# A change to a kernel

A Trainium2 kernel in raw Bass. Each change is traced through the code before it is run; then its result is given, and at the end why.

## The kernel

This version passes the check below. Parts that the changes do not touch are left out, as marked.

~~~python
from contextlib import ExitStack
import concourse.bass as bass
from concourse import mybir
F32 = mybir.dt.float32
F32R = mybir.dt.float32r
ALU = mybir.AluOpType
ACT = mybir.ActivationFunctionType
P = 128
GT = 4
LN_EPS = 1e-5
NORM_EPS = 1e-12
BANK = 512
def build(nc, x, xT, W1q, b1q, W2qT_b, W1k, b1k, W2kT_b, W1v, b1v, W2v, b2v, ln_w, ln_b,
          gamma, beta, mu, scale, w1, b1, w2, b2, out):
    B, T, D = x.shape
    _, E, S = mu.shape
    H = w1.shape[2]
    ES = E * S
    KB = D // P
    SB = ES // P
    TILES = B * T // P
    GROUPS = TILES // GT
    GB = GROUPS // B
    TB = TILES // B
    GTOK = GT * P
    assert D == 256 and ES == 256 and GTOK == BANK and KB == 2 and SB == 2 and H == 64
# ... lines 27 to 31 left out
    with top:
        def sb(name, shape, dt=F32, ctx=top):
            return ctx.enter_context(nc.sbuf_tensor(name, shape, dt))
        def sem(name, ctx=top):
            return ctx.enter_context(nc.semaphore(name))
        bank = [top.enter_context(nc.psum_tensor(f"bank{i}", [P, BANK], F32)) for i in range(8)]
        x1_all = sb("x1_all", [P, TILES, D])
        r2_all = sb("r2_all", [P, TILES])
        ident = sb("ident", [P, P])
        g_rows = sb("g_rows", [P, D])
        b_rows = sb("b_rows", [P, D])
        mu_hi = sb("mu_hi", [P, KB, ES], F32R)
        mu_lo = sb("mu_lo", [P, KB, ES], F32R)
# ... lines 45 to 51 left out
        xnT_ps = bank[0:2]
# ... lines 53 to 96 left out
        z_ready = sem("z_ready")
        out_ps = bank[6:8]
# ... lines 99 to 113 left out
        def add_out(dve, a, c):
# ... lines 115 to 118 left out
            z = x1_all[:, bass.ds(n, 1), :].rearrange("p o d -> p (o d)")
            nc.vector.scalar_tensor_tensor(out=z, in0=out_tile(c), scalar=rs_o[:, c:c + 1], in1=z,
                                           op0=ALU.mult, op1=ALU.add).then_inc(z_ready, 1)
        def z_summed(dve, a, r):
            dve.wait_ge(r2_ready, a + 1)
            dve.wait_ge(z_ready, GT * a + 2 * r + 2 + GT)
        def z_statistics(a, p, r):
            nc.vector.bn_stats(st_z[:, p, r, :], x1_all[:, bass.ds(GT * a + 2 * r, 2), :].rearrange(
                "p t d -> p d t")).then_inc(z_stats, 1)
        def invert_o(pool, a, r):
            pool.wait_ge(o_ve, 2 * a + r + 1)
            pair = slice(2 * r, 2 * r + 2)
# ... lines 131 to 144 left out
        def apply_z(act, a, p, tiles):
            act.wait_ge(z_shift, a + 1)
            for t in tiles:
                xt = x1_all[:, bass.ds(GT * a + t, 1), :].rearrange("p o d -> p (o d)")
# ... lines 149 to 153 left out
        def invert_x1(pool, a, p):
# ... lines 155 to 161 left out
            pool.tensor_tensor(r2_all[:, bass.ds(GT * a, GT)], ve_x1[:, :], minus_half[:, :], ALU.pow
                               ).then_inc(r2_ready, 1)
        def scale_tokens(k, q):
            for t in range(GT):
                tile = GT * k + t
                nc.vector.scalar_tensor_tensor(
                    out=xn[q][:, t, 0:D], in0=x1_all[:, bass.ds(tile, 1), :].rearrange("p o d -> p (o d)"),
                    scalar=r2_all[:, bass.ds(tile, 1)], in1=g_rows[:, :],
# ... lines 170 to 187 left out
        def turn_xn(pe, k, q):
            pe.wait_ge(xn_ready, k + 1)
            if not (isinstance(k, int) and k == 0):
                pe.wait_ge(xnT_split, KB * k)
            for kb in range(KB):
                for t in range(GT):
                    last = nc.tensor.transpose(xnT_ps[kb][:, t * P:(t + 1) * P],
                                               xn[q][:, t, kb * P:(kb + 1) * P], ident[:, :])
# ... lines 196 to 205 left out
        with ExitStack() as attn:
# ... lines 207 to 211 left out
            staged = x1_all[:, TILES - 16:TILES, :].rearrange("p t d -> p (t d)")
# ... lines 213 to 247 left out
            mu_in = asb("mu_in", [P, KB, ES])
            mu_unit = asb("mu_unit", [P, KB, ES])
            mu_sq = mu_unit
            mu_n2 = asb("mu_n2", [P, SB])
            mu_inv = asb("mu_inv", [P, SB])
            mu_fac = asb("mu_fac", [P, SB])
            mu_diag = asb("mu_diag", [P, SB, P])
# ... lines 255 to 324 left out
            CB = TB - 1
            PB = TB - 2
            scores_ps, state_ps = bank[4], bank[5]
            m_ps, ku_ps = (scores_ps, state_ps), bank[3]
# ... lines 329 to 336 left out
            def job_bank(j, job):
                return bank[(JOBS * j + job) % 4]
            def run_groups(body, engine, after_first):
# ... lines 340 to 342 left out
                with engine.Fori(0, B - 1) as b:
                    for i in range(2, GB + 2):
                        body(GB * b + i, i % GB, b + (i - 1) // GB)
                for i in range(2, GB):
                    body(GB * (B - 1) + i, i, B - 1, more=i < GB - 1)
                body(GROUPS, 0, B - 1, project=False)
            block = attn.enter_context(nc.Block())
            @block.sync
            def _(sp):
                def load_x(g):
                    sp.dma_start(x1_all[:, bass.ds(g * GT, GT), :], x_t[:, bass.ds(g * GT, GT), :]).then_inc(x_loaded, 16)
                def load_xT(g):
                    sp.dma_start(xT_in[:, :, :], xT_t[:, :, bass.ds(g * GTOK, GTOK)]).then_inc(xT_loaded, 16)
                def load_weight(n, w):
                    sp.dma_start(w_in[:, n, :, :], w.rearrange("(k p) n -> p k n", p=P)).then_inc(weight_loaded[n], 16)
                load_weight(WK1, W1k)
                for kb in range(KB):
                    sp.dma_start(xT_in[:, kb, :], xT_t[:, kb, 0:GTOK]).then_inc(first_loaded[kb], 16)
                sp.dma_start(w2k_in[:, :, :], W2kT_b.rearrange("(k p) n -> p k n", p=P)).then_inc(fold_loaded, 16)
                sp.dma_start(w2q_in[:, :, :], W2qT_b.rearrange("(k p) n -> p k n", p=P)).then_inc(fold_loaded, 16)
# ... lines 363 to 365 left out
                for src, tile in ((b2v, b2v_rows), (ln_b, lnb_rows), (ln_w, lnw_rows)):
                    sp.dma_start(tile[:, :], src.partition_broadcast(P)).then_inc(rows_loaded, 16)
                load_x(0)
                for src, tile in ((gamma, g_rows), (beta, b_rows), (scale, scale_col)):
                    sp.dma_start(tile[:, :], src.partition_broadcast(P)).then_inc(moe_loaded, 16)
                sp.dma_start(mu_in[:, :, :], mu.rearrange("(k p) e s -> p k (e s)", p=P)).then_inc(moe_loaded, 16)
                sp.dma_start(b2_row[:, :], b2).then_inc(moe_loaded, 16)
                sp.dma_start(b1_row[:, :], b1.rearrange("(r two) h -> r (two h)", two=2)).then_inc(moe_loaded, 16)
                sp.wait_ge(w_split, 4)
                sp.wait_ge(m_done, 1)
                sp.wait_ge(ku_done, 1)
                with sp.Fori(1, GROUPS) as g:
                    sp.wait_ge(x_split, KB * g)
                    load_xT(g)
                    sp.wait_ge(xb_ready, 2 * g)
                    load_x(g)
            @block.gpsimd
            def _(pool):
                pool.memset(ident[:, :], 0.0)
# ... lines 385 to 392 left out
                pool.affine_select(out=ident[:, :], in_=ident[:, :], compare_op=ALU.not_equal, fill=1.0,
# ... lines 394 to 401 left out
                def add_ln_b(g):
                    pool.wait_ge(x_loaded, 16 * (g + 1))
                    if isinstance(g, int) and g == 0:
                        pool.wait_ge(rows_loaded, 16 * 3)
                    for r in range(2):
                        xp = x1_all[:, bass.ds(g * GT + 2 * r, 2), :]
# ... lines 408 to 413 left out
                def split_ktok(g, m):
                    pool.wait_ge(ktok_rounded, 2 * g + m + 1)
                    pair = slice(2 * m, 2 * m + 2)
                    pool.tensor_tensor(ktok_lo[:, pair, :], k_tok[:, pair, 0:D], ktok_hi[:, pair, :].bitcast(F32),
                                       ALU.subtract).then_inc(ktok_split, 1)
                def split_v(g, m):
                    pool.wait_ge(v_rounded, 2 * g + m + 1)
                    pair = slice(2 * m, 2 * m + 2)
# ... lines 422 to 452 left out
                def invert_mu_norms():
                    pool.wait_ge(mu_floored, 1)
                    pool.tensor_tensor(mu_inv[:, :], mu_n2[:, :], minus_half[:, 0:SB], ALU.pow).then_inc(mu_rs, 1)
                run_groups(body, pool, invert_mu_norms)
            @block.scalar
            def _(act):
# ... lines 459 to 464 left out
                def round_x(g):
                    first = isinstance(g, int) and g == 0
# ... lines 467 to 484 left out
                def round_ktok(g):
                    if not (isinstance(g, int) and g == 0):
# ... lines 487 to 489 left out
                    for m in range(2):
                        pair = slice(2 * m, 2 * m + 2)
# ... lines 492 to 495 left out
                def preload(ba, i):
                    act.wait_ge(carried, CB * ba + i - 1)
                    act.wait_ge(z_ready, TB * ba + i + 2 - i % 2)
                    nc.scalar.copy(out_tile(i % GT), out_tile((i - 1) % GT)).then_inc(preloaded, 1)
                def round_v(g, m):
                    act.wait_ge(v_biased, 2 * g + m + 1)
                    pair = slice(2 * m, 2 * m + 2)
# ... lines 503 to 518 left out
                def body(g, j, ba, attend=True, project=True, settle=True, more=True):
# ... lines 520 to 538 left out
                    def follow(c):
                        i = GT * ja + c
                        if i + 1 < TB:
                            round_state(ba, i + 1)
                        if i + 2 < TB:
# ... lines 544 to 582 left out
            def _(pe):
# ... lines 584 to 607 left out
                def hidden(g, j, n, m):
                    first = isinstance(g, int) and g == 0
# ... lines 610 to 627 left out
                    cols = slice(m * P, (m + 1) * P)
# ... lines 629 to 644 left out
                def mark_out():
                    for ps in out_ps:
                        last = nc.tensor.matmul(ps[:, :], ident[:, :], causal[:, :, :].rearrange("p c n -> p (c n)"),
                                                start=True, stop=True)
                    last.then_inc(out_marked, 1)
                def project_k(g, j, t):
                    pe.wait_ge(h_rounded, 6 * g + t + 3)
                    if isinstance(g, int) and g == 0:
                        pe.wait_ge(m_split, KB)
                    toks = slice(t * P, (t + 1) * P)
                    for kb in range(KB):
                        last = split3(job_bank(j, K2[t])[:, 0:KC], (h_hi[:, K_SLOT, kb, toks], h_lo[:, K_SLOT, kb, toks]),
                                      (m_hi[:, kb, :], m_lo[:, kb, :]), kb == 0, kb == KB - 1)
                    last.then_inc(k_done, 1)
                def project_v(g, j, m):
                    if isinstance(g, int) and g == 0:
# ... lines 661 to 664 left out
                    for half in range(2):
                        toks = slice((2 * m + half) * P, (2 * m + half + 1) * P)
                        for kb in range(KB):
                            last = split3(job_bank(j, V2[m])[:, half * D:(half + 1) * D],
                                          (h_hi[:, V_SLOT, kb, toks], h_lo[:, V_SLOT, kb, toks]),
                                          (w_hi[:, WV2, kb, :], w_lo[:, WV2, kb, :]), kb == 0, kb == KB - 1)
                    last.then_inc(v_done, 1)
                def turn_k(g, j, m):
                    pe.wait_ge(k_biased, GT * g + GT)
                    for t in range(GT):
                        last = nc.tensor.transpose(job_bank(j, KT[m])[:, t * P:(t + 1) * P],
                                                   k_tok[:, t, m * P:(m + 1) * P], ident[:, :])
                    last.then_inc(kT_done, 1)
                def scores(a, chunks):
                    if chunks[0] == 0:
                        if not (isinstance(a, int) and a == 0):
# ... lines 681 to 683 left out
                    for c in chunks:
                        toks = slice(c * P, (c + 1) * P)
                        for kb in range(KB):
                            last = nc.tensor.matmul(scores_ps[:, toks], kT[:, kb, toks], hq[:, kb, toks],
# ... lines 688 to 690 left out
                def read_state(ba, i, c, p, stop, hi=state_hi, lo=state_lo):
# ... lines 692 to 694 left out
                    toks = slice(c * P, (c + 1) * P)
                    for kb in range(KB):
                        last = split3(out_tile(c), (h_hi[:, p, kb, toks], h_lo[:, p, kb, toks]),
# ... lines 698 to 706 left out
                def update_state(a, c, first):
# ... lines 708 to 710 left out
                    for kb in range(KB):
                        for n, (w, r) in enumerate(((ktok_hi, v_hi), (ktok_hi, v_lo), (ktok_lo, v_hi))):
# ... lines 713 to 725 left out
                def chunk(a, ja, ba, c, p):
                    i = GT * ja + c
                    if 0 < i < TB - 1:
                        pe.wait_ge(preloaded, PB * ba + i)
                    if i == 0:
                        pe.wait_ge(z_ready, GT * a + 2)
# ... lines 732 to 739 left out
                    if i < TB - 1:
# ... lines 741 to 770 left out
                def turn_biases():
                    pe.wait_ge(bias_loaded, 16 * 3)
                    nc.tensor.transpose(scores_ps[:, 0:3 * KB], bias_rows[:, :], ident[0:3 * KB, 0:3 * KB]
                                        ).then_inc(bias_turned, 1)
                    pe.wait_ge(bias_ready, 1)
                def turn_moe_biases():
                    nc.tensor.transpose(scores_ps[:, 0:PAIRS], b1_row[:, :], ident[0:PAIRS, 0:PAIRS])
                    for kb in range(KB):
                        last = nc.tensor.transpose(scores_ps[:, (1 + kb) * E:(2 + kb) * E],
                                                   b2_row[:, kb * P:(kb + 1) * P], ident[0:E, 0:E])
                    last.then_inc(moe_turned, 1)
                def spread_mu_factors():
                    pe.wait_ge(mu_spread, SB)
                    for sblk in range(SB):
# ... lines 785 to 787 left out
                def sum_mu_squares():
                    pe.wait_ge(mu_squared, 1)
                    pe.wait_ge(ku_ready, 1)
                    for sblk in range(SB):
# ... lines 792 to 846 left out
            def _(dve):
                nc.vector.memset(rs_o[:, :], 0.0).then_inc(z_ready, GT)
# ... lines 849 to 884 left out
                def bias_k(g, j, t):
                    dve.wait_ge(k_done, GT * g + t + 1)
                    if isinstance(g, int) and g == 0:
# ... lines 888 to 894 left out
                def bias_v(g, j, m):
                    if isinstance(g, int) and g == 0:
# ... lines 897 to 917 left out
                def floor_mu():
                    dve.wait_ge(mu_summed, 1)
                    nc.vector.tensor_scalar(mu_n2[:, :], state_ps[:, 0:SB], NORM_EPS ** 2, None, ALU.max
                                            ).then_inc(mu_floored, 1)
                def mu_factors():
# ... lines 923 to 929 left out
                    for sblk in range(SB):
                        nc.vector.tensor_scalar(mu_diag[:, sblk, :], ident[:, :], mu_fac[:, sblk:sblk + 1], None,
                                                ALU.mult).then_inc(mu_spread, 1)
                def mu_units():
                    dve.wait_ge(mu_rows, 1)
                    nc.vector.tensor_tensor(mu_unit[:, :, :], mu_in[:, :, :],
                                            state_ps[:, 0:ES].unsqueeze(1).to_broadcast([P, KB, ES]),
# ... lines 937 to 942 left out
                def body(g, j, ba, attend=True, project=True, settle=True, more=True):
                    a, ja = g - 1, (j - 1) % GB
                    p = ja % 2
                    def follow(c):
                        i = GT * ja + c + 1
                        if i < TB:
# ... lines 949 to 964 left out
                    if attend:
                        follow(0)
                    split_h(g, j, WQ1, 1)
                    if attend:
                        if settle:
                            shift_z(dve, a - 1, 1 - p)
                        pair_statistics(dve, a, 0)
                        follow(1)
                        weight_out(a, 0)
                        weight_out(a, 1)
                        add_out(dve, a, 0)
                        add_out(dve, a, 1)
                        z_summed(dve, a, 0)
                    bias_k(g, j, 0)
                    bias_k(g, j, 1)
                    if attend:
                        follow(2)
                        z_statistics(a, p, 0)
                    bias_k(g, j, 2)
                    bias_k(g, j, 3)
                    if not more:
                        dve.wait_ge(hv_split, 2 * GROUPS)
                        scale_tokens(1, 1)
                    if attend:
                        follow(3)
                        pair_statistics(dve, a, 1)
                    bias_v(g, j, 0)
                    if attend:
                        weight_out(a, 2)
                        weight_out(a, 3)
                    bias_v(g, j, 1)
                    if attend:
                        add_out(dve, a, 2)
                        add_out(dve, a, 3)
                        z_summed(dve, a, 1)
                    split_gamma(g)
                    if attend:
                        z_statistics(a, p, 1)
                        z_deviation(dve, a, p)
                    else:
                        floor_mu()
                def last_body(a, ba):
                    ja, p = (GB - 1), (GB - 1) % 2
                    def tail_state(c):
                        split_state(ba, GT * ja + c, tail_hi[c], tail_lo[c])
                    floor_norms(dve, 0, 0)
                    tail_state(1)
                    mask_scores(a)
                    shift_z(dve, a - 1, 1 - p)
                    tail_state(2)
                    split_masked(a)
                    split_xnT(dve, 0, 0)
                    tail_state(3)
                    scale_tokens(2, 2)
                split_weight(WK1)
                split_first_x()
                dve.wait_ge(masks_ready, 1)
                spread_b2k()
                split_weight(WQ1)
                split_weight(WV1)
                split_weight(WV2)
                body(0, 0, 0, attend=False)
                mu_factors()
                body(1, 1, 0, settle=False)
                with dve.Fori(0, B - 1) as b:
                    for i in range(2, GB + 2):
                        body(GB * b + i, i % GB, b + (i - 1) // GB)
                for i in range(2, GB - 1):
                    body(GB * (B - 1) + i, i, B - 1)
                dve.wait_ge(x1_ready, 3 * GT + 2 * GT)
                dve.wait_ge(r2_ready, 3 + 2)
                dve.wait_ge(moe_loaded, 16 * 6)
                dve.wait_ge(x_split, KB * GROUPS)
                body(GROUPS - 1, GB - 1, B - 1, more=False)
                dve.wait_ge(v_split, 2 * GROUPS)
                last_body(GROUPS - 1, B - 1)
                dve.wait_ge(shift_ready, 1)
                dve.wait_ge(mu_ready, 1)
        with ExitStack() as moe:
            def msb(name, shape, dt=F32):
# ... lines 1045 to 1057 stand in the diff
            w1_sb = msb("w1_sb", [P, KB, E, H])
            w1_loaded = msem("w1_loaded")
            w2_loaded = msem("w2_loaded")
# ... lines 1061 to 1075 stand in the diff
            hs_block = [hs.rearrange("p r (b e s) -> p r b e s", b=B, e=2)[w * H:(w + 1) * H, :, :, w, :]
                        for w in range(2)]
            hs_blank = [hs.rearrange("p r (b e s) -> p r b e s", b=B, e=2)[w * H:(w + 1) * H, :, :, 1 - w, :]
                        for w in range(2)]
            hs_blanked = msem("hs_blanked")
            soT = slot_inT
            so = w1_sb[:, :, :, :].rearrange("p k (b e) (s h) -> p (k b) (e s h)", b=2, s=1
                                             ).rearrange("p b (s d) -> p b s d", s=SB)
            hs_done = msem("hs_done")
            hs_biased = msem("hs_biased")
            hs_ready = msem("hs_ready")
            soT_done = msem("soT_done")
            soT_ready = msem("soT_ready")
            so_ps = [bank[n] for n in (6, 7, 2, 3)]
            so_done = msem("so_done")
            so_ready = msem("so_ready")
            y = xn
            st_y = msb("st_y", [P, 2, 2, 6])
            ve_y = msb("ve_y", [P, 2, GT])
            rs_y = msb("rs_y", [P, 2, GT])
            nm_y = msb("nm_y", [P, 2, GT])
            mixed = msem("mixed")
            y_summed = msem("y_summed")
            mix_scaled = msem("mix_scaled")
            y_added = msem("y_added")
            y_stats = msem("y_stats")
            y_ve = msem("y_ve")
            y_rs = msem("y_rs")
            y_shift = msem("y_shift")
            y_normed = msem("y_normed")
            stored = [msem(f"stored{q}") for q in range(GB)]
            mix_ps = [bank[0:4], bank[4:8]]
            SUMMED = GT - 1
            LAST = GROUPS - 1
            last_normed = msem("last_normed")
            block = moe.enter_context(nc.Block())
            @block.sync
            def _(sp):
# ... lines 1114 to 1123 stand in the diff
                for pair in range(2):
                    at = GT * LAST + 2 * pair
                    sp.wait_ge(last_normed, 2 * pair + 2)
                    sp.dma_start(out_t[:, at:at + 2, :], y[LAST % GB][:, 2 * pair:2 * pair + 2, 0:D]
                                 ).then_inc(stored[LAST % GB], 16)
                for q in range(GB):
# ... lines 1130 to 1136 stand in the diff
                    pool.memset(xn[q][:, :, D:D + 1], 1.0).then_inc(ones_set, 1)
                def route(b, last, first=False):
                    for q in range(GB):
                        if not (last and q == GB - 1):
                            invert_norms(pool, GB * b + q + 1, (q + 1) % GB, minus_half[:, :])
                        if first and q == 1:
                            invert_z(pool, GROUPS - 1, 1)
                            invert_x1(pool, GROUPS - 1, 1)
                        if not (last and q >= GB - 3):
                            add_beta(pool, GB * b + q + 3, (q + 3) % GB)
                invert_o(pool, GROUPS - 1, 0)
                invert_o(pool, GROUPS - 1, 1)
                add_beta(pool, 2, 2)
                route(0, last=False, first=True)
                with pool.Fori(1, B - 1) as b:
# ... lines 1152 to 1157 stand in the diff
                    pool.wait_ge(mix_scaled, k + 1)
                    yk = y[k % GB][:, SUMMED, 0:D]
                    pool.tensor_tensor(yk, yk, x1_all[:, GT * k + SUMMED, :], ALU.add).then_inc(y_added, 1)
                def invert_deviation(k):
                    pool.wait_ge(y_ve, k + 1)
                    pool.tensor_tensor(rs_y[:, k % 2, :], ve_y[:, k % 2, :], minus_half[:, :], ALU.pow
                                       ).then_inc(y_rs, 1)
                def invert_pair_deviation(pair):
                    pool.wait_ge(y_normed, GT * (LAST - 1))
                    pool.wait_ge(y_ve, LAST + pair + 1)
                    tiles = slice(2 * pair, 2 * pair + 2)
                    pool.tensor_tensor(rs_y[:, LAST % 2, tiles], ve_y[:, LAST % 2, tiles], minus_half[:, 0:2], ALU.pow
                                       ).then_inc(y_rs, 1)
                for k in range(LAST):
                    add_residual(k)
                    invert_deviation(k)
                for pair in range(2):
                    invert_pair_deviation(pair)
            @block.scalar
            def _(act):
# ... lines 1178 to 1183 stand in the diff
                                         accum_out=rsum[:, bass.ds(TB * b + t, 1)]).then_inc(e_ready, 1)
                def step(b, t, last):
                    exps(b, t)
                    k, q = GB * b + t // GT + 1, (t // GT + 1) % GB
                    if not (last and q == 0):
                        if t % GT == 0:
                            norms(act, k, q, (0, 1))
                        if t % GT == 1:
                            round_xnT(act, k, q)
                        if t % GT == 2:
                            norms(act, k, q, (2, 3))
                def route(b, last, first=False):
                    for t in range(LEAD, TB + (0 if last else LEAD)):
                        step(b, t, last)
                        if first and t >= TB - GT:
                            if t < TB:
                                apply_z(act, GROUPS - 1, 1, (t - TB + GT,))
                    for s in range(SB):
                        act.wait_ge(slot_in_turned, SB * b + s + 1)
                        nc.scalar.copy(slot_inT[:, :, bass.ds(b, 1), s * P:(s + 1) * P],
                                       fold_ps[s][:, 0:KB * P].rearrange("p (k o n) -> p k o n", k=KB, o=1)
                                       ).then_inc(slot_inT_ready, 1)
                for t in range(LEAD):
                    step(0, t, last=False)
                route(0, last=False, first=True)
                with act.Fori(1, B - 1) as b:
                    route(b, last=False)
                route(B - 1, last=True)
                for half in range(2):
                    act.wait_ge(hs_biased, 2 * half + 2)
                    act.wait_ge(hs_blanked, 2)
                    pairs = slice(half * PAIRS // 2, (half + 1) * PAIRS // 2)
                    nc.scalar.activation(hs[:, pairs, :], hs[:, pairs, :], ACT.Gelu).then_inc(hs_ready, 1)
                for n in range(4):
                    act.wait_ge(so_done, n + 1)
                    nc.scalar.copy(so[:, n, :, :], so_ps[n][:, :].rearrange("p (s d) -> p s d", s=SB)
                                   ).then_inc(so_ready, 1)
                def scale_mix(k):
                    if k >= GB:
                        act.wait_ge(stored[k % GB], 16 * (k // GB))
                    act.wait_ge(mixed, GT * k + SUMMED + 1)
                    tile = GT * k + SUMMED
                    nc.scalar.activation(y[k % GB][:, SUMMED, 0:D], mix_ps[k % 2][SUMMED][:, 0:D], ACT.Copy,
                                         scale=rinv[:, tile:tile + 1]).then_inc(mix_scaled, 1)
                def norm_y(k):
                    act.wait_ge(y_shift, k + 1)
                    for t in range(GT):
                        yt = y[k % GB][:, t, 0:D]
                        nc.scalar.activation(yt, yt, ACT.Identity, scale=rs_y[:, k % 2, t:t + 1],
                                             bias=nm_y[:, k % 2, t:t + 1]).then_inc(y_normed, 1)
                act.wait_ge(rinv_ready, B)
                for k in range(LAST):
                    scale_mix(k)
                    if k > 0:
                        norm_y(k - 1)
                norm_y(LAST - 1)
            @block.tensor
            def _(pe):
                def logits(b, t):
                    q = t // GT % GB
                    toks = slice((t % GT) * P, (t % GT + 1) * P)
                    if t % GT == 0:
                        pe.wait_ge(xnT_split, KB * (GB * b + t // GT + 1))
                    pe.wait_ge(e_ready, TB * b + t + 1)
                    ps = log_ps[t % 2][:, 0:ES]
                    for kb in range(KB):
                        hi, lo = xnT_hi[q % 2][:, kb, toks], xnT_lo[q % 2][:, kb, toks]
                        nc.tensor.matmul(ps, hi, mu_hi[:, kb, :], start=(kb == 0), stop=False)
                        nc.tensor.matmul(ps, hi, mu_lo[:, kb, :], start=False, stop=False)
                        last = nc.tensor.matmul(ps, lo, mu_hi[:, kb, :], start=False, stop=(kb == KB - 1))
                    last.then_inc(logits_done, 1)
# ... lines 1255 to 1267 stand in the diff
                        last = nc.tensor.matmul(fold_ps[s][:, 0:D + 1], e_tok[:, t % 4, s * P:(s + 1) * P],
                                                xn[q][:, t % GT, :], start=(t == 0), stop=(t == TB - 1))
                    last.then_inc(tile_folded, 1)
                def lead(b, t, last):
                    logits(b, t)
                    k, q = GB * b + t // GT + 1, (t // GT + 1) % GB
                    if t % GT == 1 and not (last and q == 0):
                        turn_xn(pe, k, q)
                def route(b, last):
                    for t in range(TB):
                        if t < TB - 1 and not (last and t + LEAD >= TB):
                            lead(b, t + LEAD, last)
                        fold(b, t)
                    if not last:
                        lead(b, TB - 1 + LEAD, last)
                    for s in range(SB):
                        pe.wait_ge(slot_in_ready, SB * b + s + 1)
                        for db in range(KB):
                            done = nc.tensor.transpose(fold_ps[s][:, db * P:(db + 1) * P],
                                                       slot_in[:, s, db * P:(db + 1) * P], ident[:, :])
                        done.then_inc(slot_in_turned, 1)
                for t in range(LEAD):
                    lead(0, t, last=False)
                pe.wait_ge(ones_set, GB)
                with pe.Fori(0, B - 1) as b:
                    route(b, last=False)
                route(B - 1, last=True)
                pe.wait_ge(w1_loaded, 16 * KB)
                for r in range(PAIRS):
                    pe.wait_ge(slot_inT_ready, SB * B + 1 + r // 4)
                    ps = bank[2 + r // 4][:, (r % 4) * P:(r % 4 + 1) * P]
                    for kb in range(KB):
                        last = nc.tensor.matmul(ps, w1_sb[:, kb, 2 * r:2 * r + 2, :].rearrange("p e h -> p (e h)"),
                                                slot_inT[:, kb, :, 2 * r * S:(2 * r + 2) * S],
                                                start=(kb == 0), stop=(kb == KB - 1))
                    if r % 4 == 3:
                        last.then_inc(hs_done, 1)
                pe.wait_ge(w2_loaded, 32)
                for half in range(2):
                    pe.wait_ge(hs_ready, half + 1)
                    for db in range(KB):
                        ps = bank[(4, 0)[db] + half]
                        for r in range(4 * half, 4 * half + 4):
                            last = nc.tensor.matmul(ps[:, (r % 4) * P:(r % 4 + 1) * P],
                                                    w2_sb[:, r, db * P:(db + 1) * P], hs[:, r, :],
                                                    start=True, stop=True)
                        last.then_inc(soT_done, 1)
                for n in range(B):
                    pe.wait_ge(soT_ready, 3 * B + n + 1)
                    for s in range(SB):
                        for db in range(KB):
                            at = s * D + db * P
# ... lines 1320 to 1326 stand in the diff
                            pe.wait_ge(so_ready, t + 1)
                        if k > 1 and t < SUMMED:
# ... lines 1329 to 1351 stand in the diff
                        if first and t == 4:
                            z_summed(dve, a, 1)
                            z_statistics(a, p, 1)
                        if first and t == 6:
                            z_deviation(dve, a, p)
                        if first and t == 9:
                            shift_z(dve, a, p)
                        if t == TB - 1:
                            normalise_slots(b)
                        if t % GT == 1 and not (last and q == GB - 1):
                            floor_norms(dve, k + 1, (q + 1) % GB)
                        if t % GT == 2 and not (last and q >= GB - 3):
                            dve.wait_ge(tile_folded, GT * k + 4 * GT)
                            scale_tokens(k + 3, (q + 3) % GB)
                        if t % GT == 3 and not (last and q >= GB - 2):
                            split_xnT(dve, k + 2, (q + 2) % GB)
                def normalise_slots(b):
                    dve.wait_ge(tile_folded, TB * b + 2 * TB)
                    for s in range(SB):
                        nc.vector.reciprocal(colinv[:, s:s + 1], fold_ps[s][:, D:D + 1]).then_inc(colinv_ready, 1)
                    for s in range(SB):
                        dve.wait_ge(colinv_ready, SB * b + s + 1)
                        nc.vector.tensor_scalar(slot_in[:, s, :], fold_ps[s][:, 0:D], colinv[:, s:s + 1], None,
                                                ALU.mult).then_inc(slot_in_ready, 1)
                    nc.vector.reciprocal(rinv[:, bass.ds(TB * b, TB)], rsum[:, bass.ds(TB * b, TB)]
                                         ).then_inc(rinv_ready, 1)
                def finish_out(a):
                    pair_statistics(dve, a, 0)
                    weight_out(a, 0)
                    weight_out(a, 1)
                    add_out(dve, a, 0)
                    add_out(dve, a, 1)
                    pair_statistics(dve, a, 1)
                    weight_out(a, 2)
                    weight_out(a, 3)
                    add_out(dve, a, 2)
                    add_out(dve, a, 3)
                finish_out(GROUPS - 1)
                split_xnT(dve, 1, 1)
                dve.wait_ge(x1_ready, TILES - GT + 2 * GT)
                dve.wait_ge(r2_ready, GROUPS - 1 + 2)
                route(0, last=False, first=True)
                with dve.Fori(1, B - 1) as b:
                    route(b, last=False)
                dve.wait_ge(x1_ready, TILES + 2 * GT)
                dve.wait_ge(r2_ready, GROUPS + 2)
                route(B - 1, last=True)
                for half in range(2):
                    dve.wait_ge(hs_done, half + 1)
                    pairs = slice(half * PAIRS // 2, (half + 1) * PAIRS // 2)
                    for w in range(2):
                        rows = slice(w * H, (w + 1) * H)
                        ps = bank[2 + half][rows, :].rearrange("p (r b e s) -> p r b e s", b=B, e=2, s=S)
                        nc.vector.tensor_tensor(hs_block[w][:, pairs, :, :], ps[:, :, :, w, :],
                                                b1T[rows, pairs].unsqueeze(2).unsqueeze(3).to_broadcast(
                                                    [H, PAIRS // 2, B, S]), ALU.add).then_inc(hs_biased, 1)
                for half in range(2):
                    for db in range(KB):
                        dve.wait_ge(soT_done, KB * half + db + 1)
                        eh = slice(half * E // 2, (half + 1) * E // 2)
                        for n in range(B):
                            nc.vector.tensor_tensor(
                                soT[:, db, n, half * P:(half + 1) * P].rearrange("p (r e s) -> p r e s", e=2, s=S),
                                bank[(4, 0)[db] + half][:, :].rearrange("p (r n e s) -> p r n e s", n=B, e=2, s=S
                                                                        )[:, :, n, :, :],
                                b2T[:, db, eh].rearrange("p (r e) -> p r e", e=2).unsqueeze(3
                                    ).to_broadcast([P, PAIRS // 2, 2, S]), ALU.add).then_inc(soT_ready, 1)
                def sum_y(k, tiles=range(SUMMED)):
                    if k >= GB:
                        dve.wait_ge(stored[k % GB], 16 * (k // GB))
                    for t in tiles:
                        tile = GT * k + t
                        dve.wait_ge(mixed, tile + 1)
                        nc.vector.scalar_tensor_tensor(
                            out=y[k % GB][:, t, 0:D], in0=mix_ps[k % 2][t][:, 0:D], scalar=rinv[:, tile:tile + 1],
                            in1=x1_all[:, tile, :], op0=ALU.mult, op1=ALU.add).then_inc(y_summed, 1)
                def y_statistics(k):
                    for pair in range(2):
                        dve.wait_ge(y_summed, SUMMED * k + 2 + pair)
                        if pair == 1:
# ... lines 1432 to 1445 left out
                dve.wait_ge(rinv_ready, B)
# ... lines 1447 to 1475 left out
_INS = ["x", "W1q", "b1q", "W2q", "b2q", "W1k", "b1k", "W2k", "b2k", "W1v", "b1v", "W2v", "b2v", "ln_w", "ln_b",
        "ln_gamma", "ln_beta", "mu", "scale", "w1", "b1", "w2", "b2"]
_NAMES = ["L0_attn_" + n for n in _INS[:15]] + ["L0_ffn_" + n for n in _INS[15:]]
def kernel(**inputs):
# ... lines 1480 to 1492 left out
    for name in [_NAMES[0], "xT", *(n for n in _NAMES[1:] if n in laid)]:
        a = _np.ascontiguousarray(laid[name])
        arrays[f"in_{name}"] = a
        args.append(nc.dram_tensor(f"in_{name}", a.shape, _mybir.dt.from_np(a.dtype), kind="ExternalInput").ap())
    args.append(nc.dram_tensor("out_0", shape, _mybir.dt.from_np(_np.dtype("float32")), kind="ExternalOutput").ap())
# ... lines 1498 to 1500 left out
~~~

## The check

Each version is built for the chip and then run in the instruction-level simulator with its race detector on. The run must end, and the outputs must be finite and agree with the reference within bounds. A version can fail by a data race, a semaphore race, a deadlock, NaN or inf, wrong values, a read of memory that it has not written, or a refusal by the build. The simulator fills memory that was never written with NaN and refuses most reads of bytes that still belong to an earlier tile. The race detector takes semaphore waits and drains, with what follows from them, as order. Queue order serves between TensorE's matmuls and transposes, except in the row-tile case below; on another engine it does not order a compute instruction's write after an earlier compute instruction's read, whatever the distance. It also counts as data races, when nothing orders them, two engines on one PSUM bank and 32-partition quadrant, reads included; two matmuls from different row tiles of one tiling mode into one bank and quadrant; and two Pool instructions in which different Q7 cores both read or both write the same 16 partitions, the cores being counted from each operand's start partition. A wait on an engine's compute instruction covers its earlier compute instructions. Most reads of SBUF or PSUM bytes last written under another tensor's name are refused, padding included.

## Change 1, to the kernel above

~~~diff
--- before.py
+++ after.py
@@ -1045,13 +1045,16 @@
                 return sb(name, shape, dt, moe)
             def msem(name):
                 return sem(name, moe)
-            ET_all = msb("ET_all", [P, SB, TILES * P])
+            ET_all = msb("ET_all", [P, GROUPS * SB * GT, GT * 32])
             rsum = msb("rsum", [P, TILES])
             rinv = msb("rinv", [P, TILES])
             blank = msb("blank", [P, 12])
             xnT_hi.append(msb("xnT_hi1", [P, KB, GTOK], F32R))
             xnT_lo.append(msb("xnT_lo1", [P, KB, GTOK], F32R))
             e_tok = msb("e_tok", [P, 4, ES])
+            QUAD, PATCHES = 32, ES // 32
+            e_turn = [msb(f"e_turn{i}", [P, PATCHES, QUAD, GT]) for i in range(2)]
+            e_scratch = nc.dram_tensor("e_scratch", [GROUPS, PATCHES, P, GT * QUAD], F32, kind="Internal").ap()
             colinv = msb("colinv", [P, SB])
             slot_in = msb("slot_in", [P, SB, D])
             slot_inT = msb("slot_inT", [P, KB, B, ES])
@@ -1061,15 +1064,16 @@
             ones_set = msem("ones_set")
             logits_done = msem("logits_done")
             e_ready = msem("e_ready")
-            eT_done = msem("eT_done")
-            eT_ready = msem("eT_ready")
+            e_turned = msem("e_turned")
+            e_stored = msem("e_stored")
+            eT_loaded = msem("eT_loaded")
             tile_folded = msem("tile_folded")
             rinv_ready = msem("rinv_ready")
             colinv_ready = msem("colinv_ready")
             slot_in_ready = msem("slot_in_ready")
             slot_in_turned = msem("slot_in_turned")
             slot_inT_ready = msem("slot_inT_ready")
-            log_ps, eT_ps, fold_ps = bank[2:4], bank[6:8], bank[4:6]
+            log_ps, fold_ps = bank[2:4], bank[4:6]
             LEAD = 2
             w2_sb = xn_all[:, 0:PAIRS * D].rearrange("p (r d) -> p r d", r=PAIRS)
             hs = e_tok[:, :, :].rearrange("p i (r n) -> p (i r) n", n=2 * B * S)
@@ -1114,10 +1118,23 @@
                 for kb in range(KB):
                     sp.dma_start(w1_sb[:, kb, :, :], w1[:, kb * P:(kb + 1) * P, :].rearrange("e p h -> p e h")
                                  ).then_inc(w1_loaded, 16)
-                sp.wait_ge(tile_folded, TILES + TB // 2)
-                for w in range(2):
-                    sp.dma_start(w2_sb[w * H:(w + 1) * H, :, :],
-                                 w2.rearrange("(r two) h d -> two h r d", two=2)[w]).then_inc(w2_loaded, 16)
+                def exchange_e(g):
+                    sp.wait_ge(e_turned, GT * g + 2 * GT)
+                    sp.dma_start(e_scratch[g].rearrange("f p n -> p f n"),
+                                 e_turn[g % 2][:, :, :, :].rearrange("p f c t -> p f (c t)")).then_inc(e_stored, 16)
+                    sp.wait_ge(e_stored, 16 * g + 16)
+                    for f in range(PATCHES // SB):
+                        sp.dma_start(
+                            ET_all[QUAD * f:QUAD * f + QUAD, g * SB * GT:(g + 1) * SB * GT, :],
+                            e_scratch[g].rearrange("(f s) (j r) n -> f r (s j) n", s=SB, r=QUAD)[f]
+                        ).then_inc(eT_loaded, 16)
+                for g in range(GROUPS):
+                    exchange_e(g)
+                    if g == GROUPS - GB // 2 - 1:
+                        sp.wait_ge(tile_folded, TILES + TB // 2)
+                        for w in range(2):
+                            sp.dma_start(w2_sb[w * H:(w + 1) * H, :, :],
+                                         w2.rearrange("(r two) h d -> two h r d", two=2)[w]).then_inc(w2_loaded, 16)
                 for k in range(LAST):
                     sp.wait_ge(y_normed, GT * k + GT)
                     sp.dma_start(out_t[:, GT * k:GT * k + GT, :], y[k % GB][:, :, 0:D]).then_inc(stored[k % GB], 16)
@@ -1130,7 +1147,7 @@
                     sp.wait_ge(stored[q], 16 * B + (16 if q == LAST % GB else 0))
             @block.gpsimd
             def _(pool):
-                for n, (starts, at) in enumerate(((e_ready, 2), (tile_folded, TB), (eT_ready, 2),
+                for n, (starts, at) in enumerate(((e_ready, 2), (tile_folded, TB), (e_turned, GT),
                                                   (slot_inT_ready, SB))):
                     pool.memset(blank[:, n:n + 1], 0.0).then_inc(starts, at)
                 for q in range(GB):
@@ -1152,6 +1169,7 @@
                     route(b, last=False)
                 route(B - 1, last=True)
                 pool.wait_ge(tile_folded, TILES + TB)
+                pool.wait_ge(e_turned, TILES + GT)
                 for w in range(2):
                     pool.memset(hs_blank[w], 0.0).then_inc(hs_blanked, 1)
                 def add_residual(k):
@@ -1178,6 +1196,7 @@
                 def exps(b, t):
                     q = t // GT % GB
                     act.wait_ge(logits_done, TB * b + t + 1)
+                    act.wait_ge(e_turned, TB * b + t + 1)
                     act.wait_ge(xinv_ready, GB * b + t // GT + 1)
                     nc.scalar.activation(e_tok[:, t % 4, :], log_ps[t % 2][:, 0:ES], ACT.Exp, bias=shift[:, :],
                                          scale=xinv[:, q, t % GT:t % GT + 1],
@@ -1255,13 +1274,6 @@
                 def fold(b, t):
                     q = t // GT
                     pe.wait_ge(e_ready, TB * b + t + 3)
-                    pe.wait_ge(eT_ready, TB * b + t + 1)
-                    if t < 2:
-                        pe.wait_ge(z_ready, TILES + GT - 2 + 2 * t)
-                    for s in range(SB):
-                        last = nc.tensor.transpose(eT_ps[t % 2][:, s * P:(s + 1) * P],
-                                                   e_tok[:, t % 4, s * P:(s + 1) * P], ident[:, :])
-                    last.then_inc(eT_done, 1)
                     if t == 0:
                         pe.wait_ge(slot_inT_ready, SB * b + SB)
                     for s in range(SB):
@@ -1320,7 +1332,7 @@
                             last = nc.tensor.transpose(so_ps[n][:, at:at + P],
                                                        soT[:, db, n, s * P:(s + 1) * P], ident[:, :])
                     last.then_inc(so_done, 1)
-                pe.wait_ge(eT_ready, TILES + 2)
+                pe.wait_ge(eT_loaded, 16 * GT * GROUPS)
                 for k in range(GROUPS):
                     for t in range(GT):
                         if k == 0:
@@ -1329,23 +1341,27 @@
                             pe.wait_ge(y_summed, SUMMED * (k - 2) + t + 1)
                         if k > 1 and t == SUMMED:
                             pe.wait_ge(mix_scaled, k - 1)
-                        toks = slice((GT * k + t) * P, (GT * k + t + 1) * P)
                         for s in range(SB):
-                            last = nc.tensor.matmul(mix_ps[k % 2][t][:, 0:D], ET_all[:, s, toks],
+                            at = (SB * k + s) * P // QUAD
+                            group = ET_all[:, at:at + P // QUAD, :].rearrange("p j (c t) -> p t (j c)", t=GT)
+                            last = nc.tensor.matmul(mix_ps[k % 2][t][:, 0:D], group[:, t, :],
                                                     so[:, k // GB, s, :], start=(s == 0), stop=(s == SB - 1))
                         last.then_inc(mixed, 1)
             @block.vector
             def _(dve):
-                def copy_eT(b, t):
-                    dve.wait_ge(eT_done, TB * b + t + 1)
-                    nc.vector.tensor_copy(ET_all[:, :, bass.ds((TB * b + t) * P, P)],
-                                          eT_ps[t % 2][:, 0:ES].rearrange("p (s n) -> p s n", s=SB)
-                                          ).then_inc(eT_ready, 1)
+                def turn_e(b, t):
+                    g = GB * b + t // GT
+                    if t % GT == 0 and not (isinstance(b, int) and b == 0 and t < 2 * GT):
+                        dve.wait_ge(e_stored, 16 * g - 16)
+                    dve.wait_ge(e_ready, TB * b + t + 3)
+                    nc.vector.transpose(
+                        e_turn[t // GT % 2][:, :, :, t % GT].rearrange("p (f s) c -> p f s c", s=SB),
+                        e_tok[:, t % 4, :].rearrange("p (s f c) -> p f s c", s=SB, c=QUAD)).then_inc(e_turned, 1)
                 def route(b, last, first=False):
                     a, p = GROUPS - 1, 1
                     for t in range(TB):
                         q, k = t // GT, GB * b + t // GT
-                        copy_eT(b, t)
+                        turn_e(b, t)
                         if first and t == 3:
                             z_summed(dve, a, 0)
                             z_statistics(a, p, 0)
~~~

### Trace

Step 1, hunks in order.
- Declarations: `ET_all` becomes `[P, GROUPS*SB*GT, GT*32]`; new `e_turn` pair `[P, 8, 32, 4]` and DRAM `e_scratch`.
- Semaphores: `eT_done` and `eT_ready` go; `e_turned`, `e_stored`, `eT_loaded` come; `eT_ps` (banks 6, 7) goes.
- SP: `exchange_e(g)` stores and reloads each group; the w2 load moves inside that loop.
- Pool: `e_turned` starts at GT; the `hs_blank` memsets get one more wait.
- ACT: `exps` waits on `e_turned`.
- PE: `fold` loses its transposes and the `eT_ready` and `z_ready` waits; the mix waits on `eT_loaded` and reads a strided view.
- DVE: `copy_eT` becomes `turn_e`.

Step 2, sizes. `hs` views the 1024 columns of `e_tok` as PAIRS rows of 2·B·S, so B·ES = 1024 and B = 4. GB is used as 4 throughout (`q >= GB - 3`, `xn[q]`, four `stored`), though its value is in the left-out input; take TB = 16, TILES = 64, GROUPS = 16. `ET_all` holds 128·128 = 16384 floats, as before (2·8192). The two `e_turn` tiles add 2·4096 bytes. Large known tensors are 64 KiB `x1_all`, 64 KiB `ET_all`, about 16 KiB each for xn and xnT, and smaller ones, near 197 KiB with the growth. Some declarations are left out, so the total cannot be formed exactly; nothing printed shows an overflow of about 208 KiB.

Step 3, the DVE transpose. Input is `e_tok[:, t % 4, :].rearrange("p (s f c) -> p f s c", s=SB, c=QUAD)`: strides f 32, s 128, c 1, shape [128,4,2,32]. Output `e_turn[..., t % GT]` as (f s), c: strides 256, 128, 4, same shape. Do the blocks stay aligned? The inner run is 32, so each 32×32 block is one (f, s) patch. The Trainium skill's VectorE page says the engine transposes 32×32 blocks independently into SBUF, which is exactly what is wanted. Thus e_turn[32j+r, 2f+s, c, t] = e[token 32j+c, slot 128s+32f+r]. Both operands are SBUF fp32 from partition 0. The skill does not say whether a stepped output pattern is allowed for this instruction; three free dims fit the pattern form.

Step 4, the DRAM trip. The store puts e_scratch[g][2f+s, p, 4c+t]. The load view `"(f s) (j r) n -> f r (s j) n"` has j stride 32·128 = 4096 and s stride 128·128 = 16384 = 4·4096, so (s j) merges. Partition 32f+r of `ET_all`, row 8g+4s+j, column 4c+t gets the slot 128s+32f+r and the token 32j+c of tile 4g+t. The SBUF sides step partitions in dim 0 only, with 32 rows from 0, 32, 64, 96. Four loads cover all 128 partitions.

Step 5, the mix read. For k=5, s=1: at = 11·128/32 = 44 = 8·5+4. `"p j (c t) -> p t (j c)"`: j stride 128 = 32·4, so j and c merge with step 4. `group[:, t, :]` is 128 partitions by 128 tokens in order 32j+c, which is the token order of the tile. Partition p is slot 128s+p, matching `so[:, k // GB, s, :]`. Both operands stay fp32. Layout closes.

Step 6, `e_turned` counts. The start is 4, each turn adds 1. Does a Pool increment get confused with a DVE one? `exps(0)` needs `e_turned >= 1`, and `turn_e(0)` needs `e_ready >= 3`, which needs `exps(0)`; so only the Pool's 4 can meet the first wait. Tile n waits n+1, so tiles 0..n-4 are turned: the last turn that read `e_tok[n % 4]` is n-4. For tile 63: 64, so turns 0..59. The fold read of n-4 is covered by `logits_done` n, since `logits(n)` is issued after `fold(n-3)` on PE.

Step 7, `e_stored` and the `e_turn` slots. Store g waits 4g+8, all four turns of group g. `turn_e` at group g waits 16g-16, stores 0..g-2: g=2 waits 16, store 0; g=15 waits 224, stores 0..13. SP waits `16 * g + 16` before another store, so one store at a time uses that semaphore, and the full multiple means the data landed. The loads follow this wait, so the scratch is written first. With b=0, groups 0 and 1 skip the wait and touch fresh slots. b is a register in the middle loop, and `isinstance(b, int)` makes the wait stand there.

Step 8, `eT_loaded`. Loads share it across groups, which the Trainium skill's DMA page warns about for partial counts. The only wait is `16 * GT * GROUPS` = 1024, and there are PATCHES//SB = 4 loads in each of 16 groups: 64·16 = 1024. Only the full total can meet it.

Step 9, SP and deadlock. After g = 13 SP waits `tile_folded >= 72`: 16 start plus 56 folds, groups 0..13. Those folds need exps through tile 55, hence turns through 51; turns of groups 12 and 13 need stores at most 11. Group 15's turns need store 13, already issued. No cycle. w2 lands in xn[0] and xn[1] (2048 of 2056 floats), whose last folds are the 56 waited for.

Step 10, order formerly carried by removed waits. DVE once followed PE through `eT_done`.
- `split_xnT(k+2)` at tile 4k+3 overwrites what logits of group k read. Now `e_ready` for tile 4k+3 comes after `logits_done` of it. Covered.
- `scale_tokens` has its own `tile_folded` wait; `normalise_slots` likewise, covering PE's earlier reads of `slot_in`.
- PE's `z_ready` wait guarded banks 6 and 7 from DVE's `add_out`. The next PE write there is `so_ps`, behind `soT_ready`, a later DVE instruction.
- `fold_ps` is guarded by `slot_inT_ready`, kept.
- `rsum` is read after `tile_folded` and `e_ready`.

Step 11, `e_tok` reused as `hs`. DVE writes `hs_block` over bytes that its own `turn_e` read, and queue order does not serve there. The path is `turn_e(63)`, then `slot_in_ready` from DVE, PE `slot_in_turned`, ACT `slot_inT_ready`, PE `hs_done`, DVE wait. For half 0 the PE wait is 9 = start 2 + 7, the last batch's first copy, still after that turn. Pool's memsets wait `e_turned` 68 = 64+4. Both close.

Step 12, progress of DVE, ACT and PE. If `split_xnT(k+2)` at tile 4k+3 depends on ACT's rounding at step 4k+5 (its body is left out), that step's exps needs count 4k+6, turn 4k+1, already issued. `fold(n)` needs `exps(n)`, and at `t == 0` also the `slot_inT_ready` count of the batch before. At the batch end `fold(TB-2)` follows `logits(TB)`, which needs the split done at group GB-2. No wait looks forward.

Step 13, weighing. Layout, counts and reuse all close. The riskiest new access is DVE's rewrite of `e_tok` as `hs`, closed by `dve.wait_ge(hs_done, half + 1)` through `slot_in_ready`. What remains open is the stepped output of the transpose and the exact space total. The forecast is a pass.

Verdict before the run: it passes the check (chance of passing: 85 in 100).

### Result

The version passed the check.

## Why change 1 passed

A near version failed with a data race:

~~~text
RaceCondition: Single-core race (core 0)
WRITE(e_tok) without proper synchronization with prior op READ(e_tok) which is DVE instruction #803, but this WRITE is only synchronized with DVE instructions through #802.
Prior Instruction I-6702 : DVE StreamTranspose wait:S[e_ready]>=63 out=[dt.float32@e_turn1_set:[[1024, 128], [4, 256]]] in=[dt.float32@e_tok_set:[[1024, 128], [32, 4], [128, 2], [1, 32]]]  update:S[e_turned]++1
Current Instruction I-4640 :  PL Memset wait:S[tile_folded]>=80 out=[dt.float32@e_tok_set+16:[[1024, 64], [32, 32], [1, 16]]] mode=Const constant=0  update:S[hs_blanked]++1
~~~

From that version to this one (the hunks that bear on the fault; 4 others are left out):

~~~diff
--- before.py
+++ after.py
@@ -1179,4 +1170,5 @@
                 route(B - 1, last=True)
                 pool.wait_ge(tile_folded, TILES + TB)
+                pool.wait_ge(e_turned, TILES + GT)
                 for w in range(2):
                     pool.memset(hs_blank[w], 0.0).then_inc(hs_blanked, 1)
~~~

The change moves the transposing read of `e_tok` from PE to DVE; the fold matmuls still read it on PE. In the kernel before the change PE's `nc.tensor.transpose` read it before the fold matmuls on the same queue, so `pool.wait_ge(tile_folded, TILES + TB)` covered those reads when Pool overwrote the bytes through `hs_blank`.

With `turn_e`, `tile_folded` reaches DVE only indirectly. All 64 folds need `exps` of tile 63, whose `act.wait_ge(e_turned, TB * b + t + 1)` asks for 64. With the Pool's initial 4, that proves 60 turns, tiles 0 to 59. Tiles 60 to 63 stay unordered.

The near version's message names this pair: the `StreamTranspose` with `S[e_ready]>=63`, tile 60 since 60 + 3 = 63, against the Pool `Memset` with `S[tile_folded]>=80`. The memset spans `e_tok` from offset 16.

The version that passed adds `pool.wait_ge(e_turned, TILES + GT)`, 68 = 4 + 64, which proves every turn finished. The deciding rule, from the check: waits give order, and a write needs one after another engine's read. DVE's own `hs_block` writes are ordered by the chain through `slot_in_ready`, `slot_in_turned`, `slot_inT_ready` and `hs_done`. The chip was not run.

The trace in hindsight. The forecast was right. Step 11 decided it: it closes the Pool memsets by "68 = 64+4", and step 6 has the count behind it, "turns 0..59". Step 13 names DVE's rewrite as the riskiest access; the near run broke on Pool's, which step 11 had closed. Step 2 inferred TB = 16 from the uses of GB, since the input is left out, and the message's 80 = 64 + 16 agrees; its space total rests on left-out declarations. Step 12 rests on the unseen `split_xnT` body. The result settles both open doubts, the stepped transpose output and the space, for the build and simulator only.

To carry over. When one of a buffer's readers moves to another engine, recount every wait that guards reuse of those bytes. Here a semaphore reached through a four-slot ring proves only the turns four tiles back.
